# A change to a kernel

A Trainium2 kernel in Tile for eight cores. Each change is traced through the code before it is run; then its result is given, and at the end why.

## The inputs

From the reference program:

~~~python
kernel_name = 'mk_early_fusion_d1_tok_img1024_r4_4a8fe6'
~~~

The reference program's inputs, by name, type and shape, before any split over the cores:

~~~text
x: bfloat16 [16, 3, 96, 96]
txt: bfloat16 [16, 32, 256]
L0_tok_W: bfloat16 [768, 256]
L0_tok_b: bfloat16 [256]
L0_tok_cls_token: bfloat16 [1, 1, 256]
L0_tok_pos_embedding: bfloat16 [1, 37, 256]
L0_tok_gamma: bfloat16 [256]
L0_tok_beta: bfloat16 [256]
L0_attn_Wq: bfloat16 [256, 256]
L0_attn_bq: bfloat16 [256]
L0_attn_Wk: bfloat16 [256, 256]
L0_attn_bk: bfloat16 [256]
L0_attn_Wv: bfloat16 [256, 256]
L0_attn_bv: bfloat16 [256]
L0_attn_Wg: bfloat16 [256, 256]
L0_attn_bg: bfloat16 [256]
L0_attn_Wo: bfloat16 [256, 256]
L0_attn_bo: bfloat16 [256]
L0_attn_gamma: bfloat16 [256]
L0_attn_beta: bfloat16 [256]
L0_ffn_w1s: bfloat16 [256, 1024]
L0_ffn_w2s: bfloat16 [256, 1024]
L0_ffn_w3s: bfloat16 [1024, 256]
L0_ffn_W1: bfloat16 [8, 256, 1024]
L0_ffn_W2: bfloat16 [8, 256, 1024]
L0_ffn_W3: bfloat16 [8, 1024, 256]
L0_ffn_Wg: bfloat16 [256, 8]
~~~

## The kernel

This version passes the check below.

~~~python
import numpy as np
import ml_dtypes
from concourse import mybir, bass
from concourse import replica_groups as rg
from concourse.libnrt import PhysicalAddress, get_dma_mask_from_physical
BF = mybir.dt.bfloat16
F32 = mybir.dt.float32
U32 = mybir.dt.uint32
I32 = mybir.dt.int32
AF = mybir.ActivationFunctionType
OP = mybir.AluOpType
AX = mybir.AxisListType
ET = mybir.EngineType
ALL3 = ("core_a", "core_b", "hbm")
S = 69
NP = 36
NI = 37
E = 256
EPS = 1e-5
CAP = 128
CH, NCH = 92, 3
H = 64
I_ID, I_L, I_MASK, I_MEAN, I_ONE, I_PAR, I_TRI = 0, 128, 192, 261, 389, 527, 529
I_R0, I_TAB = 657, 785
I_END = 793
def input_shard_spec():
    return {"x": (ALL3, None, None, None), "txt": (ALL3, None, None)}
def _consts():
    c = np.zeros((128, I_END), np.float32)
    c[:, I_ID:I_ID + 128] = np.eye(128)
    L = np.zeros((39, 64), np.float32)
    for m in range(NP):
        L[m + 1, m] = 1.0
        L[NI, m] = 1.0
    L[0, NP] = 1.0
    L[NI + 1, NP] = 1.0
    c[:39, I_L:I_L + 64] = L
    pos = np.array([r + 1 for r in range(NP)] + [0] + list(range(NI, S)))
    t = pos[:, None]
    s = pos[None, :]
    c[:S, I_MASK:I_MASK + S] = np.where(s >= t, 0.99 ** np.maximum(s - t, 0).astype(np.float64), 0.0) * 0.25
    c[:, I_MEAN:I_MEAN + 128] = 1.0 / 256
    c[:, I_ONE:I_ONE + 138] = 1.0
    p = np.arange(128)
    c[:, I_PAR] = ((p // 16) % 2 == 0)
    c[:, I_PAR + 1] = ((p // 16) % 2 == 1)
    c[:, I_TRI:I_TRI + 128] = np.triu(np.ones((128, 128)))
    c[0, I_R0:I_R0 + 128] = 1.0
    c[0, I_TAB:I_TAB + 8] = np.arange(8) * CAP
    return c.astype(ml_dtypes.bfloat16)
def _tab():
    t = np.zeros((8, 128, 8 + NCH), np.float32)
    for r in range(8):
        for e in range(8):
            t[r, 0, e] = (e % 2) * CAP if e // 2 == r % 4 else -1.0e6
        for c in range(NCH):
            t[r, :, 8 + c] = CH * c + np.arange(128) < S * (r % 4)
    return t.astype(ml_dtypes.bfloat16)
def _phys(arm, r):
    return rg.logical_to_physical_core_id(arm.logical - arm.logical % 8 + r, arm.node_id_4)
def _target(arm, r):
    phys = _phys(arm, r)
    return PhysicalAddress.from_phys(phys, node_id=arm.node_id_4), get_dma_mask_from_physical(int(arm) % 128, int(phys) % 128)
def _incoming(arm, r):
    return bin(get_dma_mask_from_physical(int(_phys(arm, r)) % 128, int(arm) % 128)).count("1")
def kernel(tc, ins, outs):
    nc = tc.nc
    V, A, G, T, SY = nc.vector, nc.scalar, nc.gpsimd, nc.tensor, nc.sync
    out = outs[0]
    cst_d = nc.inline_tensor(_consts(), name="cst_d")
    tab_d = nc.inline_tensor(_tab(), name="tab_d")
    x = ins["x"]
    B2 = range(2)
    with tc.sbuf_pool(name="w", bufs=1) as wp, tc.sbuf_pool(name="sb", bufs=2) as sb, \
            tc.psum_pool(name="ps", bufs=1) as ps, tc.manual_schedule():
        def W(name, shape, dt=BF):
            return wp.tile(shape, dt, name=name)
        def PS(name, shape, tag, bufs, dt=F32):
            return ps.tile(shape, dt, name=name, tag=tag, bufs=bufs)
        def row1(name):
            return ins[name][:].rearrange("(o e) -> o e", o=1)
        A.preload_act_table_set("natural_log_exp_and_others")
        zt = W("zt", [128, 512])
        xt = W("xt", [112, 2, 576])
        wt = W("wt", [112, 8, E])
        brow = W("brow", [128, 5, E])
        epst = W("epst", [128, 1], F32)
        V.memset(xt[32:64].rearrange("p b w -> p (b w)").bitcast(F32), 0.0)
        V.memset(zt[:].bitcast(F32), 0.0)
        V.memset(wt[32:64].rearrange("p q e -> p (q e)").bitcast(F32), 0.0)
        V.memset(epst[:], EPS)
        V.memset(brow[:].rearrange("p a e -> p (a e)").bitcast(F32), 0.0)
        wv_ = ins["L0_tok_W"][:, :].rearrange("(c q) e -> c q e", q=16)
        def xload(c, b, eng):
            eng.dma_start(out=xt[16 * c:16 * c + 16, b].rearrange("p (h w) -> p h w", h=6),
                          in_=x[b, c].rearrange("(h p) w -> p h w", p=16))
        G.dma_start(out=wt[64:112], in_=wv_[:, 8:16])
        for c in range(3):
            for b in B2:
                xload(c, b, (SY, A)[b])
        SY.dma_start(out=wt[0:48], in_=wv_[:, 0:8])
        cst = W("cst", [128, I_END])
        R = W("R", [39, E])
        G.dma_start(out=R[0:NI], in_=ins["L0_tok_pos_embedding"][0])
        G.dma_start(out=cst[:], in_=cst_d[:, :])
        G.dma_start(out=R[NI:NI + 1], in_=row1("L0_tok_b"))
        G.dma_start(out=R[NI + 1:NI + 2], in_=ins["L0_tok_cls_token"][0])
        h = [W("h%d" % b, [S, E]) for b in B2]
        tgam = W("tgam", [101, E])
        tbet = W("tbet", [101, E])
        wr = W("wr", [128, 2, 8])
        vrow = W("vrow", [1, 2, E])
        SY.dma_start(out=tgam[:], in_=row1("L0_tok_gamma").to_broadcast([101, E]))
        SY.dma_start(out=tbet[:], in_=row1("L0_tok_beta").to_broadcast([101, E]))
        def wload(name, eng):
            t_ = W(name, [128, 2, E])
            eng.dma_start(out=t_[:], in_=ins[name][:, :].rearrange("(k p) e -> p k e", p=128))
            return t_
        wo = wload("L0_attn_Wo", SY)
        SY.dma_start(out=wr[:], in_=ins["L0_ffn_Wg"][:, :].rearrange("(k p) e -> p k e", p=128))
        wq = wload("L0_attn_Wq", SY)
        wk = wload("L0_attn_Wk", SY)
        for b in B2:
            G.dma_start(out=h[b][NI:S], in_=ins["txt"][b])
        G.dma_start(out=vrow[:, 0], in_=row1("L0_attn_gamma"))
        G.dma_start(out=vrow[:, 1], in_=row1("L0_attn_beta"))
        G.dma_start(out=brow[0:1, 4], in_=row1("L0_attn_bo"))
        for i, nm in enumerate(["bq", "bk", "bv", "bg"]):
            G.dma_start(out=brow[0:1, i], in_=row1("L0_attn_" + nm))
        wv = wload("L0_attn_Wv", SY)
        wg = wload("L0_attn_Wg", SY)
        WN = ["L0_ffn_W1", "L0_ffn_W2", "L0_ffn_W3"]
        def ffn_tiles(tag):
            return W("w1" + tag, [128, 2, 1024]), W("w2" + tag, [128, 2, 1024]), W("w3" + tag, [128, 8, E])
        def ffn_load(tiles, srcs):
            for t_, a in zip(tiles, srcs):
                SY.dma_start(out=t_[:], in_=a.rearrange("(k p) i -> p k i", p=128))
        ws = ffn_tiles("s")
        we = [ffn_tiles(str(i)) for i in range(2)]
        ffn_load(ws[0:2], [ins["L0_ffn_w%ds" % i][:, :] for i in (1, 2)])
        pid = SY.partition_id()
        mine = [[ins[n][bass.ds((pid % 4) * 2 + i, 1)].rearrange("o a b -> (o a) b") for n in WN] for i in range(2)]
        ffn_load(we[0][0:2], mine[0][0:2])
        tab = W("tab", [128, 8 + NCH])
        SY.dma_start(out=tab[:], in_=tab_d[bass.ds(pid, 1)].rearrange("o p e -> (o p) e"))
        ffn_load(we[1][0:2], mine[1][0:2])
        ffn_load([we[0][2]], [mine[0][2]])
        ident = cst[:, I_ID:I_ID + 128]
        ones = cst[:, I_ONE:I_ONE + 138]
        def warm(n, cols=512, tag="L"):
            if n:
                d = PS("dum", [128, 512], tag, 1)
                for _ in range(n):
                    T.matmul(d[:, 0:cols], zt[:, 0:128], zt[:, 0:cols], start=True, stop=True)
        def bn_(src, n, nm):
            st_ = sb.tile([n, 6], F32, name="st" + nm)
            V.bn_stats(st_[:], src)
            return st_
        def aggr(st_, n, nm):
            mv_ = sb.tile([n, 2], F32, name="mv" + nm)
            V.bn_aggr(mv_[:], st_[:])
            return mv_
        def rstd(mv_, n, nm):
            rs_ = sb.tile([n, 1], F32, name="rs" + nm)
            A.activation(rs_[:], mv_[:, 1:2], AF.Ln, bias=epst[0:n])
            A.activation(rs_[:], rs_[:], AF.Exp, scale=-0.5)
            return rs_
        mhalf = W("mhalf", [S, 1], F32)
        V.memset(mhalf[:], -0.5)
        def rstd2(mv_, nm):
            ve_ = sb.tile([S, 1], F32, name="ve" + nm)
            rs_ = sb.tile([S, 1], F32, name="rs" + nm)
            V.tensor_scalar(ve_[:], mv_[:, 1:2], EPS, None, OP.add)
            G.tensor_tensor(rs_[:], ve_[:], mhalf[:], OP.pow)
            return rs_
        def tpose(src, nm):
            pt = PS("pt" + nm, [128, 2, S + 1], "A", 2, BF)
            for k in range(2):
                T.transpose(pt[:, k, 0:S], src[:, 128 * k:128 * k + 128], ident[0:S, 0:S])
            return pt[:, :, 0:S]
        warm(9)
        V.tensor_copy(xt[64:112, 0, 0:568], xt[0:48, 0, 8:576])
        V.tensor_copy(xt[64:112, 1, 0:568], xt[0:48, 1, 8:576])
        pe_ = PS("pe", [101, E], "A", 2)
        T.matmul(pe_[0:64], cst[0:39, I_L:I_L + 64], R[:], start=True, stop=False)
        T.matmul(pe_[64:64 + NI], cst[0:39, I_L:I_L + NI], R[:], start=True, stop=False)
        for i in range(8):
            for b in B2:
                T.matmul(pe_[64 * b:64 * b + NP], xt[:, b].rearrange("p (n q) -> p n q", q=16)[:, :, i], wt[:, i], start=False, stop=(i == 7))
        pw = PS("pw", [128, 4, 128], "A", 2, BF)
        for kj in range(2):
            for ki in range(2):
                T.transpose(pw[:, 2 * kj + ki], wo[:, ki, 128 * kj:128 * kj + 128], ident)
        pm = PS("pm", [128, 24], "P", 1)
        for k in range(2):
            T.matmul(pm[:, 0:8], cst[:, I_MEAN:I_MEAN + 128], wr[:, k], start=(k == 0), stop=(k == 1))
        warm(3)
        warm(3, 256)
        woT = W("woT", [128, 2, E])
        wrf = W("wrf", [128, 2, 8], F32)
        wrp = W("wrp", [128, 2, 2, 8])
        parf = W("parf", [128, 2], F32)
        st0 = bn_(pe_[:], 101, "0")
        V.tensor_copy(parf[:], cst[:, I_PAR:I_PAR + 2])
        mv0 = aggr(st0, 101, "0")
        rs0 = rstd(mv0, 101, "0")
        A.copy(woT[:].rearrange("p a b -> p (a b)"), pw[:].rearrange("p a b -> p (a b)"))
        t0 = sb.tile([101, E], BF, name="t0")
        V.tensor_tensor(wrf[:], wr[:], pm[:, 0:8].unsqueeze(1).to_broadcast([128, 2, 8]), OP.subtract)
        V.scalar_tensor_tensor(t0[:], pe_[:], mv0[:, 0:1], tgam[:], OP.subtract, OP.mult)
        V.tensor_copy(wrp[:, 0], wrf[:])
        for b in B2:
            r = slice(64 * b, 64 * b + NI)
            V.scalar_tensor_tensor(h[b][0:NI], t0[r], rs0[r], tbet[r], OP.mult, OP.add)
        st10 = bn_(h[0][:], S, "1")
        V.tensor_tensor(wrp[:, 1], wrf[:], wrp[:, 0], OP.subtract)
        mv1 = [aggr(st10, S, "1")]
        st11 = bn_(h[1][:], S, "1")
        hT = [W("hT%d" % b, [128, 2, S]) for b in B2]
        pt = tpose(h[0], "h0")
        A.copy(hT[0][:], pt)
        rs1 = [rstd(mv1[0], S, "1")]
        warm(1)
        pt = tpose(h[1], "h1")
        warm(1)
        for ki in range(2):
            o = pm[:, 8 + 8 * ki:16 + 8 * ki]
            n = 0
            for kj in range(2):
                for z in range(2):
                    T.matmul(o, woT[:, kj, 128 * ki:128 * ki + 128], wrp[:, z, kj], start=(n == 0), stop=(n == 3))
                    n += 1
        pb = PS("pb", [128, 3, 2, 2], "sc", 2, BF)
        for vi in range(3):
            for k in range(2):
                src = brow[0:1, 4] if vi == 2 else vrow[:, vi]
                T.transpose(pb[:, vi, k, 0:1], src[:, 128 * k:128 * k + 128], ident[0:1, 0:1])
        warm(4, 256)
        mv1.append(aggr(st11, S, "1"))
        rs1.append(rstd(mv1[1], S, "1"))
        scr = W("scr", [S, 1])
        A.activation(scr[:], rs1[1][:], AF.Gelu)
        A.copy(hT[1][:], pt)
        xn = [sb.tile([S, E], BF, name="xn") for b in B2]
        xnT = [W("xnT%d" % b, [128, 2, S]) for b in B2]
        def norm1(b):
            V.tensor_scalar(xn[b][:], h[b][:], mv1[b][:, 0:1], rs1[b][:], OP.subtract, OP.mult)
            p_ = tpose(xn[b], "x%d" % b)
            warm(3, 256)
            return p_
        col = W("col", [128, 2, 2], F32)
        wwf = W("wwf", [128, 2, 2, 8], F32)
        wow = W("wow", [128, 2, 2, 2, 8])
        wog = W("wog", [128, 2, 2, E])
        boc = W("boc", [128, 2])
        pt = norm1(0)
        V.tensor_scalar(col[:], pb[:, 0:2, :, 0], 0.5, None, OP.mult)
        V.tensor_copy(boc[:], pb[:, 2, :, 0])
        V.tensor_copy(xnT[0][:], pt)
        V.tensor_scalar(xn[1][:], h[1][:], mv1[1][:, 0:1], rs1[1][:], OP.subtract, OP.mult)
        XP = W("XP", [CH, 2 * NCH, E])
        OHP = W("OHP", [CH, 2 * NCH, 8])
        Y = [W("Y%d" % i, [128, 4, E]) for i in range(2)]
        every = [W("every%d" % b, [S, 8, E]) for b in B2]
        iotaA = W("iotaA", [128, 2, 2, H])
        iotaB = W("iotaB", [S, 2, 8, H], F32)
        for p in range(2):
            G.iota(iotaA[:, p], pattern=[[CAP, 2], [1, H]], base=1 + H * p, channel_multiplier=0, allow_small_or_imprecise_dtypes=True)
        for b in B2:
            G.memset(every[b][:].rearrange("p r e -> p (r e)").bitcast(F32), 0.0)
        for p in range(2):
            G.iota(iotaB[:, p], pattern=[[CAP, 8], [1, H]], base=1 + H * p, channel_multiplier=0, allow_small_or_imprecise_dtypes=True)
        iota8 = W("iota8", [S, 8], U32)
        G.iota(iota8[:], pattern=[[1, 8]], base=0, channel_multiplier=0)
        POOL = [ET.Pool]
        coll = tc.collective(replica_groups=[list(range(8))],
                             shared_outs=[XP[:], OHP[:], Y[0][:], Y[1][:], every[0][:], every[1][:]], sems=8)
        cc = coll.__enter__()
        s_oh, s_x, s_y, s_f = cc.sems[0:2], cc.sems[2:4], cc.sems[4:6], cc.sems[6:8]
        def group(arm):
            return [arm.logical % 8 // 4 * 4 + m for m in range(4)]
        def mask_of(arm, src, ranks):
            mask_ = 0xffff
            for r in ranks:
                mask_ &= get_dma_mask_from_physical(int(_phys(arm, src)) % 128, int(_phys(arm, r)) % 128)
            return mask_
        def send(arm, ranks, sem, moves):
            pas = [_target(arm, r)[0] for r in ranks]
            pieces_ = [([src], [bass.Dst(dst, rid=pa.rid, pnc=pa.pnc, write_sem=sem.sem) for pa in pas]) for dst, src in moves]
            cc.remote_dma_fused([bass.RemoteDMATransfer(dma_engine_mask=mask_of(arm, arm.logical % 8, ranks), pieces=pieces_)])
        def arrivals(arm, senders, ranks):
            return sum(bin(mask_of(arm, r, ranks)).count("1") for r in senders)
        def send_quad(*moves):
            for arm in tc.SwitchCoreId(POOL, n=128):
                gr, me = group(arm), arm.logical % 4
                for sem, buf, src, b in moves:
                    if b is None:
                        pieces_ = [(buf[:, me], src)]
                    else:
                        pieces_, o = [], S * me
                        while o < S * (me + 1):
                            n = min(S * (me + 1), CH * (o // CH + 1)) - o
                            pieces_.append((buf[o % CH:o % CH + n, NCH * b + o // CH], src[o - S * me:o - S * me + n]))
                            o += n
                    send(arm, gr, sem, pieces_)
                for sem, buf, src, b in moves:
                    cc.wait_inc(sem, arrivals(arm, gr, gr), acquire=[buf[:] if b is None else buf[:, NCH * b:NCH * b + NCH]])
        qe = [W("qe%d" % b, [128, 2, 2, S]) for b in B2]
        kt = [W("kt%d" % b, [128, 2, S]) for b in B2]
        def qk(b):
            r = []
            for wi, w, tag in ((1, wk, "sc"), (0, wq, "B")):
                pq = PS("pq", [128, 2, S], tag, 2)
                r.append(pq)
                for m in range(2):
                    T.matmul(pq[:, m], brow[:, wi, 128 * m:128 * m + 128], ones[:, 0:S], start=True, stop=False)
                    for k in range(2):
                        T.matmul(pq[:, m], w[:, k, 128 * m:128 * m + 128], xnT[b][:, k], start=False, stop=(k == 1))
            return r
        def qsplit(b, pq):
            V.tensor_tensor(qe[b][:], pq[:].unsqueeze(1).to_broadcast([128, 2, 2, S]),
                            parf[:].unsqueeze(2).unsqueeze(3).to_broadcast([128, 2, 2, S]), OP.mult)
        pk0, pq0 = qk(0)
        pt1 = tpose(xn[1], "x1")
        A.copy(kt[0][:], pk0[:])
        pmo = pm[:, 8:24].rearrange("p (k e) -> p k e", k=2)
        for vi in range(2):
            V.tensor_tensor(wwf[:, vi], pmo, col[:, vi].unsqueeze(2).to_broadcast([128, 2, 8]), OP.mult)
        V.tensor_copy(wow[:, :, 0], wwf[:])
        V.tensor_copy(xnT[1][:], pt1)
        qsplit(0, pq0)
        pk1, pq1 = qk(1)
        A.copy(kt[1][:], pk1[:])
        mask = cst[0:S, I_MASK:I_MASK + S]
        mk = mask.unsqueeze(1).to_broadcast([S, 4, S])
        sm = [[sb.tile([S, 4, S], BF, name="sm", bufs=8) for j in range(4)] for b in B2]
        def scores(b, j, tag):
            psc = PS("psc", [S, 2, 2, S], tag, 2)
            r = slice(32 * j, 32 * j + 32)
            for m in range(2):
                T.matmul(psc[:, m], kt[b][r, m], qe[b][r, :, m], start=True, stop=True)
            return psc[:].rearrange("p m q s -> p (m q) s")
        def decay(b, j, pv_):
            V.tensor_tensor(sm[b][j][:], pv_, mk, OP.mult)
        def decay2(b, j, pv_):
            sc_ = sb.tile([S, 4, S], BF, name="scb")
            A.copy(sc_[:], pv_)
            return lambda: V.tensor_tensor(sm[b][j][:], sc_[:], mk, OP.mult)
        vt = [W("vt%d" % b, [S, E]) for b in B2]
        ge = [sb.tile([S, E], F32, name="ge") for b in B2]
        sig = [W("sig%d" % b, [S, E]) for b in B2]
        def proj1(o, b, w, bi):
            T.matmul(o, ones[:, 0:S], brow[:, bi], start=True, stop=False)
            for k in range(2):
                T.matmul(o, xnT[b][:, k], w[:, k], start=False, stop=(k == 1))
        def av(b, js):
            for j in js:
                for m in range(2):
                    for q in range(2):
                        hd = m * 8 + j * 2 + q
                        T.matmul(pr[b][:, 16 * hd:16 * hd + 16], sm[b][j][:, 2 * m + q], vt[b][:, 16 * hd:16 * hd + 16], start=True, stop=True)
        def gate1(b, pg):
            A.activation(ge[b][:], pg, AF.Tanh, scale=0.5)
            A.activation(sig[b][:], ge[b][:], AF.Identity, bias=1.0)
        for vi in (1, 0):
            for k in range(2):
                G.tensor_scalar(wog[:, vi, k], wo[:, k], col[:, vi, k:k + 1], None, OP.mult)
        p0 = scores(0, 0, "sc")
        p3 = scores(0, 3, "A")
        p1 = scores(0, 1, "sc")
        p2 = scores(0, 2, "A")
        def proj_to(b, w, bi):
            o = PS("pv", [S, E], "B", 2)
            proj1(o[:], b, w, bi)
            return o
        pv0 = proj_to(0, wv, 2)
        pg0 = proj_to(0, wg, 3)
        decay(0, 0, p0)
        d3 = decay2(0, 3, p3)
        qsplit(1, pq1)
        d2 = decay2(0, 2, p2)
        A.copy(vt[0][:], pv0[:])
        decay(0, 1, p1)
        d3()
        p0 = scores(1, 0, "sc")
        p3 = scores(1, 3, "A")
        p1 = scores(1, 1, "sc")
        p2 = scores(1, 2, "A")
        gate1(0, pg0[:])
        pv1 = proj_to(1, wv, 2)
        d2()
        V.tensor_tensor(wow[:, :, 1], wwf[:], wow[:, :, 0], OP.subtract)
        decay(1, 0, p0)
        d3 = decay2(1, 3, p3)
        d2 = decay2(1, 2, p2)
        A.copy(vt[1][:], pv1[:])
        pr = [PS("pr%d" % b, [S, E], "PL"[b], 1) for b in B2]
        av(0, (0, 1, 3, 2))
        pg1 = proj_to(1, wg, 3)
        gate1(1, pg1[:])
        decay(1, 1, p1)
        d3()
        st20 = bn_(pr[0][:], S, "2")
        d2()
        mv20 = aggr(st20, S, "2")
        rs20 = rstd2(mv20, "2")
        u = [sb.tile([S, E], BF, name="u") for b in B2]
        y = [sb.tile([S, E], BF, name="y") for b in B2]
        sigT = [W("sigT%d" % b, [128, 2, S]) for b in B2]
        yT = [W("yT%d" % b, [128, 2, S]) for b in B2]
        plg, po = [None] * 2, [None] * 2
        def proj(b):
            po[b] = PS("po", [S, E], "B", 2)
            T.matmul(po[b][:], ones[:, 0:S], brow[:, 4], start=True, stop=False)
            T.matmul(po[b][:], ident[0:S, 0:S], h[b][:], start=False, stop=False)
            for k in range(2):
                T.matmul(po[b][:], sigT[b][:, k], wog[:, 1, k], start=False, stop=False)
        def proj_y(b):
            for k in range(2):
                T.matmul(po[b][:], yT[b][:, k], wog[:, 0, k], start=False, stop=(k == 1))
        def logits(b):
            plg[b] = PS("plg", [S, 8], "sc", 2)
            for z in range(2):
                for k in range(2):
                    T.matmul(plg[b][:], boc[:, k:k + 1].to_broadcast([128, S]), wrp[:, z, k], start=(z + k == 0), stop=False)
                    T.matmul(plg[b][:], hT[b][:, k], wrp[:, z, k], start=False, stop=False)
                    T.matmul(plg[b][:], sigT[b][:, k], wow[:, 1, z, k], start=False, stop=False)
        def logits_y(b):
            for z in range(2):
                for k in range(2):
                    T.matmul(plg[b][:], yT[b][:, k], wow[:, 0, z, k], start=False, stop=(z + k == 2))
        x2 = [W("x2%d" % b, [S, E]) for b in B2]
        h2 = [W("h2%d" % b, [S, E], F32) for b in B2]
        oh = W("oh", [S, 2, 8])
        x2T = W("x2T", [128, 2, 2, S])
        mx = [sb.tile([S, 8], F32, name="mx") for b in B2]
        mi = [sb.tile([S, 8], U32, name="mi") for b in B2]
        def onehot(b):
            V.tensor_tensor(oh[:, b], iota8[:], mi[b][:, 0:1].to_broadcast([S, 8]), OP.is_equal)
        def gated(b, mv_):
            V.scalar_tensor_tensor(u[b][:], pr[b][:], mv_[:, 0:1], sig[b][:], OP.subtract, OP.mult)
        hts = W("hts", [128, 8, 2, S])
        w1s, w2s, w3s = ws
        def up(w, its, rhs, n, tag):
            pp = PS("pup", [128, len(its), n], tag[0], tag[1])
            for j, it in enumerate(its):
                for k in range(2):
                    T.matmul(pp[:, j], w[:, k, 128 * it:128 * it + 128], rhs[k], start=(k == 0), stop=(k == 1))
            return pp
        def shared_up(b, g, t1, t2):
            its = range(4 * g, 4 * g + 4)
            rhs = [x2T[:, k, b] for k in range(2)]
            return up(w1s, its, rhs, S, t1), up(w2s, its, rhs, S, t2)
        def gelu(pp, dt=BF):
            m, n = pp[0].shape[1:]
            gl = sb.tile([128, m, n], BF, name="gl%d" % (m * n), bufs=3)
            A.activation(gl[:], pp[0][:], AF.Gelu)
            return gl
        def glu(dst, pp, gl, i0=0, i1=None):
            V.tensor_tensor(dst, pp[1][:, i0:i1], gl[:, i0:i1], OP.mult)
        tri, r0 = cst[:, I_TRI:I_TRI + 128], cst[:, I_R0:I_R0 + 128]
        cn = W("cn", [CH, 8])
        q = W("q", [CH, 2, NCH, 8], F32)
        val = W("val", [CH, 2, NCH], F32)
        Sg = W("Sg", [CH, 3 * NCH, 2 * H])
        def pos_mm(b, tag):
            pp = PS("pos", [128, 2, NCH, 8], tag[0], tag[1])
            o = OHP[:, NCH * b:NCH * b + NCH]
            mm = [(pp[:], tri[0:CH], o.unsqueeze(1).to_broadcast([CH, 2, NCH, 8]))]
            mm += [(pp[:, :, d:NCH], ones[0:CH, 0:128], o[:, 0:NCH - d].unsqueeze(1).to_broadcast([CH, 2, NCH - d, 8])) for d in range(1, NCH)]
            if b:
                mm += [(pp[:], r0[0:CH], cn[:].unsqueeze(1).unsqueeze(1).to_broadcast([CH, 2, NCH, 8]))]
            mm += [(pp[:, 1], r0, tab[:, 0:8].unsqueeze(1).to_broadcast([128, NCH, 8]))]
            for i, (o_, l_, r_) in enumerate(mm):
                T.matmul(o_, l_, r_, start=(i == 0), stop=(i == len(mm) - 1))
            return pp
        def val_of(b, pp):
            o = OHP[:, NCH * b:NCH * b + NCH]
            V.scalar_tensor_tensor(q[:, b], pp[0:CH, 0], CAP + 0.5, o, OP.is_le, OP.mult)
            V.tensor_tensor(q[:, b], pp[0:CH, 1], q[:, b], OP.mult)
            V.tensor_reduce(val[:, b], q[:, b], AX.X, OP.add)
        def pick(eng, p, b):
            for c in range(NCH):
                eng.tensor_scalar(Sg[:, NCH * (p + b) + c], iotaA[0:CH, p].rearrange("p i s -> p (i s)"), val[:, b, c:c + 1], None, OP.is_equal)
        xsT = [W("xsT%d" % p, [128, 2, 2, H]) for p in range(2)]
        def gather(p):
            xs = PS("xs", [128, 2, 2, H], "A", 2)
            n = NCH * (1 + p)
            for k in range(2):
                for c in range(n):
                    T.matmul(xs[:, k].rearrange("p i s -> p (i s)"), XP[:, c, 128 * k:128 * k + 128], Sg[:, NCH * p + c], start=(c == 0), stop=(c == n - 1))
            A.copy(xsT[p][:].rearrange("p k i s -> p (k i s)"), xs[:].rearrange("p k i s -> p (k i s)"))
        ht = [[W("ht%d%d" % (p, i), [128, 8, H]) for i in range(2)] for p in range(2)]
        ys = [W("ys%d" % p, [128, E]) for p in range(2)]
        def expert_up(p, i, its=range(8)):
            rhs = [xsT[p][:, k, i] for k in range(2)]
            return up(we[i][0], its, rhs, H, ("sc", 2)), up(we[i][1], its, rhs, H, ("B", 2))
        def expert_down(p, py):
            for it in range(8):
                for i in range(2):
                    T.matmul(py[H * i:H * i + H], ht[p][i][:, it], we[i][2][:, it], start=(it == 0), stop=(it == 7))
        def own_pos(pp):
            T.matmul(pp[:], tri[0:S, 0:S], oh[:], start=True, stop=False)
            T.matmul(pp[:, 1], r0[0:CH, 0:S], cn[:], start=False, stop=False)
            for c in range(NCH):
                T.matmul(pp[:], tab[0:CH, 8 + c:9 + c].to_broadcast([CH, S]), OHP[:].rearrange("p (b c) e -> p b c e", b=2)[:, :, c], start=False, stop=(c == NCH - 1))
        own = W("own", [S, 2], F32)
        qo = W("qo", [S, 2, 8], F32)
        to = W("to", [S, 2, 8], F32)
        mxf = W("mxf", [128, 1], F32)
        mxi = W("mxi", [128, 1], I32)
        bas = W("bas", [S, 8], F32)
        G.iota(bas[:], pattern=[[CAP, 8]], base=0, channel_multiplier=0, allow_small_or_imprecise_dtypes=True)
        def own_codes(pp):
            V.scalar_tensor_tensor(qo[:], pp[:], CAP + 0.5, oh[:], OP.is_le, OP.mult)
            V.tensor_tensor(to[:], pp[:], bas[:].unsqueeze(1).to_broadcast([S, 2, 8]), OP.add)
            V.tensor_tensor(to[:], to[:], qo[:], OP.mult)
            V.tensor_reduce(own[:], to[:], AX.X, OP.add)
        ST = [W("ST%d" % i, [128, 4, S]) for i in range(3)]
        So = [W("So%d" % i, [S, 8 * H]) for i in range(3)]
        def own_sel(i, eng):
            b, p = ((0, 0), (0, 1), (1, 1))[i]
            eng.tensor_scalar(So[i][:], iotaB[:, p].rearrange("p e s -> p (e s)"), own[:, b:b + 1], None, OP.is_equal)
        def own_T(i, tag):
            pt_ = PS("pST", [128, 4, S + 1], tag[0], tag[1], BF)
            for m in range(4):
                T.transpose(pt_[:, m, 0:S], So[i][:, 128 * m:128 * m + 128], ident[0:S, 0:S])
            return pt_
        A2_, B2_, SC, P1, L1 = ("A", 2), ("B", 2), ("sc", 2), ("P", 1), ("L", 1)
        d3 = [sb.tile([S, E], BF, name="d3") for b in B2]
        def center3(b, mv_):
            V.tensor_scalar(d3[b][:], po[b][:], mv_[:, 0:1], None, OP.subtract)
        def scale3(b, rs_):
            V.tensor_scalar(x2[b][:], d3[b][:], rs_[:], None, OP.mult)
        gated(0, mv20)
        av(1, (0, 1, 3, 2))
        pt = tpose(sig[0], "s0")
        A.copy(sigT[0][:], pt)
        st21 = bn_(pr[1][:], S, "2")
        V.tensor_scalar(y[0][:], u[0][:], rs20[:], None, OP.mult)
        mv21 = aggr(st21, S, "2")
        rs21 = rstd2(mv21, "2")
        gated(1, mv21)
        proj(0)
        pt = tpose(sig[1], "s1")
        A.copy(sigT[1][:], pt)
        pt = tpose(y[0], "y0")
        A.copy(yT[0][:], pt)
        logits(0)
        proj(1)
        proj_y(0)
        logits_y(0)
        V.tensor_scalar(y[1][:], u[1][:], rs21[:], None, OP.mult)
        st30 = bn_(po[0][:], S, "3")
        pt = tpose(y[1], "y1")
        A.copy(yT[1][:], pt)
        logits(1)
        V.max(mx[0][:], plg[0][:])
        mv30 = aggr(st30, S, "3")
        V.max_index(mi[0][:], mx[0][:], plg[0][:])
        rs30 = rstd2(mv30, "3")
        onehot(0)
        send_quad((s_oh[0], OHP, oh[:, 0], 0))
        center3(0, mv30)
        proj_y(1)
        logits_y(1)
        st31 = bn_(po[1][:], S, "3")
        scale3(0, rs30)
        send_quad((s_x[0], XP, x2[0], 0))
        V.max(mx[1][:], plg[1][:])
        mv31 = aggr(st31, S, "3")
        V.max_index(mi[1][:], mx[1][:], plg[1][:])
        rs31 = rstd2(mv31, "3")
        onehot(1)
        center3(1, mv31)
        send_quad((s_oh[1], OHP, oh[:, 1], 1))
        warm(2, 512, "P")
        ptx = tpose(x2[0], "z0")
        A.copy(x2T[:, :, 0], ptx)
        A.copy(h2[0][:], po[0][:])
        warm(1, 512, "P")
        u00 = shared_up(0, 0, P1, L1)
        scale3(1, rs31)
        send_quad((s_x[1], XP, x2[1], 1))
        V.tensor_copy(we[1][2][0:1, 0, 0:1], x2[1][0:1, 0:1])
        ffn_load([we[1][2], w3s], [mine[1][2], ins["L0_ffn_w3s"][:, :]])
        ptx = tpose(x2[1], "z1")
        g00 = gelu(u00)
        A.copy(x2T[:, :, 1], ptx)
        A.copy(h2[1][:], po[1][:])
        pos0 = pos_mm(0, A2_)
        val_of(0, pos0)
        pick(V, 0, 0)
        V.tensor_scalar(cn[:], pos0[0:CH, 0, NCH - 1], float(H), None, OP.max)
        pick(G, 1, 0)
        u01 = shared_up(0, 1, SC, B2_)
        g01 = gelu(u01)
        u11 = shared_up(1, 1, SC, B2_)
        gather(0)
        g11 = gelu(u11)
        glu(hts[:, 4:8, 0], u01, g01)
        pos1 = pos_mm(1, A2_)
        glu(hts[:, 4:8, 1], u11, g11)
        val_of(1, pos1)
        e0 = expert_up(0, 0)
        pick(V, 1, 1)
        V.tensor_reduce(mxf[:], pos1[:, 0, NCH - 1], AX.X, OP.max)
        glu(hts[:, 0:4, 0], u00, g00)
        ge0 = gelu(e0)
        e1 = expert_up(0, 1)
        glu(ht[0][0][:], e0, ge0)
        V.tensor_copy(mxi[:], mxf[:])
        ge1 = gelu(e1)
        gather(1)
        u10 = shared_up(1, 0, P1, L1)
        po_ = PS("posown", [S, 2, 8], "A", 2)
        own_pos(po_)
        glu(ht[0][1][:], e1, ge1)
        own_codes(po_)
        own_sel(0, G)
        own_sel(1, G)
        g10 = gelu(u10)
        glu(hts[:, 0:4, 1], u10, g10)
        e0 = expert_up(1, 0)
        py0 = PS("py", [128, E], "A", 2)
        expert_down(0, py0)
        ge0 = gelu(e0)
        A.copy(ys[0][:], py0[:])
        send_quad((s_y[0], Y[0], ys[0][:], None))
        glu(ht[1][0][:], e0, ge0)
        own_sel(2, V)
        for g in range(2):
            e1 = expert_up(1, 1, range(4 * g, 4 * g + 4))
            ge1 = gelu(e1)
            glu(ht[1][1][:, 4 * g:4 * g + 4], e1, ge1)
        py1 = [PS("py", [128, 128], "A", 2) for k in range(2)]
        for g in range(2):
            for k in range(2):
                for it in range(4 * g, 4 * g + 4):
                    for i in range(2):
                        T.matmul(py1[k][H * i:H * i + H], ht[1][i][:, it], we[i][2][:, it, 128 * k:128 * k + 128], start=(it == 0), stop=(it == 7))
        A.copy(ys[1][:, 0:128], py1[0][:])
        V.tensor_copy(ys[1][:, 128:256], py1[1][:])
        send_quad((s_y[1], Y[1], ys[1][:], None))
        for i in range(2):
            pt = own_T(i, (P1, L1)[i])
            A.copy(ST[i][:], pt[:, :, 0:S])
        pt = own_T(2, SC)
        A.copy(ST[2][:], pt[:, :, 0:S])
        pys = PS("pys", [128, 2, 2, S], "B", 2)
        syT = W("syT", [128, 2, 2, S])
        for k in range(2):
            for it in range(8):
                T.matmul(pys[:, k], w3s[:, it, 128 * k:128 * k + 128], hts[:, it], start=(it == 0), stop=(it == 7))
        A.copy(syT[:], pys[:])
        acc = [PS("acc%d" % b, [S, E], "sc", 2) for b in B2]
        for m in range(4):
            T.matmul(acc[0][:], ST[0][:, m], Y[0][:, m], start=(m == 0), stop=False)
        for b in B2:
            for k in range(2):
                T.matmul(acc[b][:, 128 * k:128 * k + 128], syT[:, k, b], ident, start=(b == 1 and k == 0), stop=False)
        for b in B2:
            for m in range(4):
                T.matmul(acc[b][:], ST[1 + b][:, m], Y[1][:, m], start=False, stop=(m == 3))
        fin = [W("fin%d" % b, [S, E]) for b in B2]
        for b in B2:
            V.tensor_tensor(fin[b][:], acc[b][:], h2[b][:], OP.add)
        mxv = nc.values_load(mxi[96:97, 0:1], engines=[ET.PE, ET.Activation, ET.Pool, ET.SP], min_val=0, max_val=8 * S)
        with tc.If(mxv > CAP):
            ov = W("ov", [S, 2, 8], F32)
            wf = ffn_tiles("f")
            for b in B2:
                G.tensor_scalar(ov[:, b, 0:1], own[:, b:b + 1], 0.5, None, OP.is_lt)
                G.tensor_scalar(ov[:, b], oh[:, b], ov[:, b, 0:1], None, OP.mult)
            for e in range(8):
                ffn_load(wf, [ins[n][e] for n in WN])
                w1, w2, w3 = wf
                for b in B2:
                    hf = sb.tile([128, 8, S], BF, name="hf")
                    for g in range(2):
                        p1 = PS("p1", [128, 4, S], "sc", 2)
                        p2 = PS("p2", [128, 4, S], "B", 2)
                        for pp, w in ((p1, w1), (p2, w2)):
                            for j in range(4):
                                it = 4 * g + j
                                for k in range(2):
                                    T.matmul(pp[:, j], w[:, k, 128 * it:128 * it + 128], x2T[:, k, b], start=(k == 0), stop=(k == 1))
                        gl = sb.tile([128, 4, S], BF, name="glf")
                        gu = sb.tile([128, 4, S], BF, name="glu")
                        A.activation(gl[:], p1[:], AF.Gelu)
                        A.copy(gu[:], p2[:])
                        G.tensor_tensor(hf[:, 4 * g:4 * g + 4], gu[:], gl[:], OP.mult)
                    py = PS("pyf", [S, E], "L", 1)
                    for it in range(8):
                        T.matmul(py[:], hf[:, it], w3[:, it], start=(it == 0), stop=(it == 7))
                    yf = sb.tile([S, E], BF, name="yf")
                    A.mul(yf[:], py[:], ov[:, b, e:e + 1])
                    G.tensor_tensor(fin[b][:], yf[:], fin[b][:], OP.add)
        for arm in tc.SwitchCoreId(POOL, n=128):
            me = arm.logical % 8
            for b in B2:
                send(arm, [0], s_f[b], [(every[b][d:d + r1 - r0, me], fin[b][r0:r1]) for r0, r1, d in ((0, NP, 1), (NP, NI, 0), (NI, S, NI))])
            if me == 0:
                for b in B2:
                    cc.wait_inc(s_f[b], arrivals(arm, range(8), [0]), acquire=[every[b][:]])
        coll.__exit__(None, None, None)
        ov_ = out[:, :, :].rearrange("(r b) s e -> b s r e", b=2)
        for b in B2:
            SY.dma_start(out=ov_[b], in_=every[b][:])
~~~

## The check

Each version is built for the chip and then run in the instruction-level simulator with its race detector on. The run must end, and the outputs must be finite and agree with the reference within bounds. A version can fail by a data race, a semaphore race, a deadlock, NaN or inf, wrong values, a read of memory that it has not written, or a refusal by the build. The simulator fills memory that was never written with NaN and refuses most reads of bytes that still belong to an earlier tile. Tile gives a tile its slot at its first write; tiles of one tag take their slots in the order in which the code first writes them, while other ready work may be reordered; a deadlock over slots is found when the kernel is built.

## Change 1, to the kernel above

~~~diff
--- before.py
+++ after.py
@@ -80,15 +80,17 @@
         def row1(name):
             return ins[name][:].rearrange("(o e) -> o e", o=1)
         A.preload_act_table_set("natural_log_exp_and_others")
-        zt = W("zt", [128, 512])
+        zt = W("zt", [128, 256])
         xt = W("xt", [112, 2, 576])
         wt = W("wt", [112, 8, E])
         brow = W("brow", [128, 5, E])
         epst = W("epst", [128, 1], F32)
+        mhalf = W("mhalf", [S, 1], F32)
+        V.memset(wt[32:64].rearrange("p q e -> p (q e)").bitcast(F32), 0.0)
+        V.memset(zt[:].bitcast(F32), 0.0)
         V.memset(xt[32:64].rearrange("p b w -> p (b w)").bitcast(F32), 0.0)
-        V.memset(zt[:].bitcast(F32), 0.0)
-        V.memset(wt[32:64].rearrange("p q e -> p (q e)").bitcast(F32), 0.0)
         V.memset(epst[:], EPS)
+        V.memset(mhalf[:], -0.5)
         V.memset(brow[:].rearrange("p a e -> p (a e)").bitcast(F32), 0.0)
         wv_ = ins["L0_tok_W"][:, :].rearrange("(c q) e -> c q e", q=16)
         def xload(c, b, eng):
@@ -98,13 +100,13 @@
         for c in range(3):
             for b in B2:
                 xload(c, b, (SY, A)[b])
-        SY.dma_start(out=wt[0:48], in_=wv_[:, 0:8])
+        G.dma_start(out=wt[0:48], in_=wv_[:, 0:8])
         cst = W("cst", [128, I_END])
         R = W("R", [39, E])
+        G.dma_start(out=cst[:], in_=cst_d[:, :])
         G.dma_start(out=R[0:NI], in_=ins["L0_tok_pos_embedding"][0])
-        G.dma_start(out=cst[:], in_=cst_d[:, :])
-        G.dma_start(out=R[NI:NI + 1], in_=row1("L0_tok_b"))
-        G.dma_start(out=R[NI + 1:NI + 2], in_=ins["L0_tok_cls_token"][0])
+        SY.dma_start(out=R[NI:NI + 1], in_=row1("L0_tok_b"))
+        SY.dma_start(out=R[NI + 1:NI + 2], in_=ins["L0_tok_cls_token"][0])
         h = [W("h%d" % b, [S, E]) for b in B2]
         tgam = W("tgam", [101, E])
         tbet = W("tbet", [101, E])
@@ -144,12 +146,12 @@
         tab = W("tab", [128, 8 + NCH])
         SY.dma_start(out=tab[:], in_=tab_d[bass.ds(pid, 1)].rearrange("o p e -> (o p) e"))
         ffn_load(we[1][0:2], mine[1][0:2])
-        ffn_load([we[0][2]], [mine[0][2]])
         ident = cst[:, I_ID:I_ID + 128]
         ones = cst[:, I_ONE:I_ONE + 138]
         def warm(n, cols=512, tag="L"):
+            n, cols = n * (1 + cols // 512), min(cols, 256)
             if n:
-                d = PS("dum", [128, 512], tag, 1)
+                d = PS("dum", [128, 256], tag, 1)
                 for _ in range(n):
                     T.matmul(d[:, 0:cols], zt[:, 0:128], zt[:, 0:cols], start=True, stop=True)
         def bn_(src, n, nm):
@@ -165,8 +167,6 @@
             A.activation(rs_[:], mv_[:, 1:2], AF.Ln, bias=epst[0:n])
             A.activation(rs_[:], rs_[:], AF.Exp, scale=-0.5)
             return rs_
-        mhalf = W("mhalf", [S, 1], F32)
-        V.memset(mhalf[:], -0.5)
         def rstd2(mv_, nm):
             ve_ = sb.tile([S, 1], F32, name="ve" + nm)
             rs_ = sb.tile([S, 1], F32, name="rs" + nm)
@@ -182,11 +182,13 @@
         V.tensor_copy(xt[64:112, 0, 0:568], xt[0:48, 0, 8:576])
         V.tensor_copy(xt[64:112, 1, 0:568], xt[0:48, 1, 8:576])
         pe_ = PS("pe", [101, E], "A", 2)
-        T.matmul(pe_[0:64], cst[0:39, I_L:I_L + 64], R[:], start=True, stop=False)
-        T.matmul(pe_[64:64 + NI], cst[0:39, I_L:I_L + NI], R[:], start=True, stop=False)
+        T.matmul(pe_[0:64], zt[:, 0:64], zt[:], start=True, stop=False)
+        T.matmul(pe_[64:64 + NI], zt[:, 0:NI], zt[:], start=True, stop=False)
         for i in range(8):
             for b in B2:
-                T.matmul(pe_[64 * b:64 * b + NP], xt[:, b].rearrange("p (n q) -> p n q", q=16)[:, :, i], wt[:, i], start=False, stop=(i == 7))
+                T.matmul(pe_[64 * b:64 * b + NP], xt[:, b].rearrange("p (n q) -> p n q", q=16)[:, :, i], wt[:, i], start=False, stop=False)
+        T.matmul(pe_[0:64], cst[0:39, I_L:I_L + 64], R[:], start=False, stop=True)
+        T.matmul(pe_[64:64 + NI], cst[0:39, I_L:I_L + NI], R[:], start=False, stop=True)
         pw = PS("pw", [128, 4, 128], "A", 2, BF)
         for kj in range(2):
             for ki in range(2):
@@ -209,19 +211,34 @@
         V.tensor_tensor(wrf[:], wr[:], pm[:, 0:8].unsqueeze(1).to_broadcast([128, 2, 8]), OP.subtract)
         V.scalar_tensor_tensor(t0[:], pe_[:], mv0[:, 0:1], tgam[:], OP.subtract, OP.mult)
         V.tensor_copy(wrp[:, 0], wrf[:])
-        for b in B2:
+        pb = PS("pb", [128, 3, 2, 2], "sc", 2, BF)
+        for vi in range(3):
+            for k in range(2):
+                src = brow[0:1, 4] if vi == 2 else vrow[:, vi]
+                T.transpose(pb[:, vi, k, 0:1], src[:, 128 * k:128 * k + 128], ident[0:1, 0:1])
+        col = W("col", [128, 2, 2], F32)
+        for vi in range(2):
+            V.tensor_scalar(col[:, vi], pb[:, vi, :, 0], (-0.5, 0.5)[vi], None, OP.mult)
+        wog = W("wog", [128, 2, 2, E])
+        def wog_(vi):
+            for k in range(2):
+                G.tensor_scalar(wog[:, vi, k], wo[:, k], col[:, vi, k:k + 1], None, OP.mult)
+        wog_(1)
+        def h_of(b):
             r = slice(64 * b, 64 * b + NI)
             V.scalar_tensor_tensor(h[b][0:NI], t0[r], rs0[r], tbet[r], OP.mult, OP.add)
+        h_of(0)
         st10 = bn_(h[0][:], S, "1")
         V.tensor_tensor(wrp[:, 1], wrf[:], wrp[:, 0], OP.subtract)
         mv1 = [aggr(st10, S, "1")]
+        rs1 = [rstd(mv1[0], S, "1")]
+        h_of(1)
         st11 = bn_(h[1][:], S, "1")
         hT = [W("hT%d" % b, [128, 2, S]) for b in B2]
-        pt = tpose(h[0], "h0")
-        A.copy(hT[0][:], pt)
-        rs1 = [rstd(mv1[0], S, "1")]
+        pth = [None] * 2
+        pth[0] = tpose(h[0], "h0")
         warm(1)
-        pt = tpose(h[1], "h1")
+        pth[1] = tpose(h[1], "h1")
         warm(1)
         for ki in range(2):
             o = pm[:, 8 + 8 * ki:16 + 8 * ki]
@@ -230,34 +247,31 @@
                 for z in range(2):
                     T.matmul(o, woT[:, kj, 128 * ki:128 * ki + 128], wrp[:, z, kj], start=(n == 0), stop=(n == 3))
                     n += 1
-        pb = PS("pb", [128, 3, 2, 2], "sc", 2, BF)
-        for vi in range(3):
-            for k in range(2):
-                src = brow[0:1, 4] if vi == 2 else vrow[:, vi]
-                T.transpose(pb[:, vi, k, 0:1], src[:, 128 * k:128 * k + 128], ident[0:1, 0:1])
-        warm(4, 256)
-        mv1.append(aggr(st11, S, "1"))
-        rs1.append(rstd(mv1[1], S, "1"))
+        warm(2, 256)
         scr = W("scr", [S, 1])
-        A.activation(scr[:], rs1[1][:], AF.Gelu)
-        A.copy(hT[1][:], pt)
+        A.activation(scr[:], rs1[0][:], AF.Gelu)
+        for b in B2:
+            A.copy(hT[b][:], pth[b])
         xn = [sb.tile([S, E], BF, name="xn") for b in B2]
         xnT = [W("xnT%d" % b, [128, 2, S]) for b in B2]
+        wwf = W("wwf", [128, 2, 2, 8], F32)
+        wow = W("wow", [128, 2, 2, 2, 8])
+        boc = W("boc", [128, 2])
         def norm1(b):
             V.tensor_scalar(xn[b][:], h[b][:], mv1[b][:, 0:1], rs1[b][:], OP.subtract, OP.mult)
-            p_ = tpose(xn[b], "x%d" % b)
-            warm(3, 256)
-            return p_
-        col = W("col", [128, 2, 2], F32)
-        wwf = W("wwf", [128, 2, 2, 8], F32)
-        wow = W("wow", [128, 2, 2, 2, 8])
-        wog = W("wog", [128, 2, 2, E])
-        boc = W("boc", [128, 2])
-        pt = norm1(0)
-        V.tensor_scalar(col[:], pb[:, 0:2, :, 0], 0.5, None, OP.mult)
+        norm1(0)
+        mv1.append(aggr(st11, S, "1"))
         V.tensor_copy(boc[:], pb[:, 2, :, 0])
-        V.tensor_copy(xnT[0][:], pt)
-        V.tensor_scalar(xn[1][:], h[1][:], mv1[1][:, 0:1], rs1[1][:], OP.subtract, OP.mult)
+        rs1.append(rstd2(mv1[1], "1"))
+        wog_(0)
+        pt0 = tpose(xn[0], "x0")
+        warm(2, 256)
+        V.tensor_copy(xnT[0][:], pt0)
+        pmo = pm[:, 8:24].rearrange("p (k e) -> p k e", k=2)
+        for vi in range(2):
+            V.tensor_tensor(wwf[:, vi], pmo, col[:, vi].unsqueeze(2).to_broadcast([128, 2, 8]), OP.mult)
+        V.tensor_copy(wow[:, :, 0], wwf[:])
+        norm1(1)
         XP = W("XP", [CH, 2 * NCH, E])
         OHP = W("OHP", [CH, 2 * NCH, 8])
         Y = [W("Y%d" % i, [128, 4, E]) for i in range(2)]
@@ -266,10 +280,6 @@
         iotaB = W("iotaB", [S, 2, 8, H], F32)
         for p in range(2):
             G.iota(iotaA[:, p], pattern=[[CAP, 2], [1, H]], base=1 + H * p, channel_multiplier=0, allow_small_or_imprecise_dtypes=True)
-        for b in B2:
-            G.memset(every[b][:].rearrange("p r e -> p (r e)").bitcast(F32), 0.0)
-        for p in range(2):
-            G.iota(iotaB[:, p], pattern=[[CAP, 8], [1, H]], base=1 + H * p, channel_multiplier=0, allow_small_or_imprecise_dtypes=True)
         iota8 = W("iota8", [S, 8], U32)
         G.iota(iota8[:], pattern=[[1, 8]], base=0, channel_multiplier=0)
         POOL = [ET.Pool]
@@ -307,10 +317,10 @@
                     cc.wait_inc(sem, arrivals(arm, gr, gr), acquire=[buf[:] if b is None else buf[:, NCH * b:NCH * b + NCH]])
         qe = [W("qe%d" % b, [128, 2, 2, S]) for b in B2]
         kt = [W("kt%d" % b, [128, 2, S]) for b in B2]
-        def qk(b):
+        def qk(b, tk):
             r = []
-            for wi, w, tag in ((1, wk, "sc"), (0, wq, "B")):
-                pq = PS("pq", [128, 2, S], tag, 2)
+            for wi, w, tag, n in ((1, wk) + tk, (0, wq, "B", 2)):
+                pq = PS("pq", [128, 2, S], tag, n)
                 r.append(pq)
                 for m in range(2):
                     T.matmul(pq[:, m], brow[:, wi, 128 * m:128 * m + 128], ones[:, 0:S], start=True, stop=False)
@@ -320,17 +330,6 @@
         def qsplit(b, pq):
             V.tensor_tensor(qe[b][:], pq[:].unsqueeze(1).to_broadcast([128, 2, 2, S]),
                             parf[:].unsqueeze(2).unsqueeze(3).to_broadcast([128, 2, 2, S]), OP.mult)
-        pk0, pq0 = qk(0)
-        pt1 = tpose(xn[1], "x1")
-        A.copy(kt[0][:], pk0[:])
-        pmo = pm[:, 8:24].rearrange("p (k e) -> p k e", k=2)
-        for vi in range(2):
-            V.tensor_tensor(wwf[:, vi], pmo, col[:, vi].unsqueeze(2).to_broadcast([128, 2, 8]), OP.mult)
-        V.tensor_copy(wow[:, :, 0], wwf[:])
-        V.tensor_copy(xnT[1][:], pt1)
-        qsplit(0, pq0)
-        pk1, pq1 = qk(1)
-        A.copy(kt[1][:], pk1[:])
         mask = cst[0:S, I_MASK:I_MASK + S]
         mk = mask.unsqueeze(1).to_broadcast([S, 4, S])
         sm = [[sb.tile([S, 4, S], BF, name="sm", bufs=8) for j in range(4)] for b in B2]
@@ -342,10 +341,10 @@
             return psc[:].rearrange("p m q s -> p (m q) s")
         def decay(b, j, pv_):
             V.tensor_tensor(sm[b][j][:], pv_, mk, OP.mult)
-        def decay2(b, j, pv_):
-            sc_ = sb.tile([S, 4, S], BF, name="scb")
+        def decay2(b, j, pv_, eng):
+            sc_ = sb.tile([S, 4, S], BF, name="scb", bufs=4)
             A.copy(sc_[:], pv_)
-            return lambda: V.tensor_tensor(sm[b][j][:], sc_[:], mk, OP.mult)
+            return lambda: eng.tensor_tensor(sm[b][j][:], sc_[:], mk, OP.mult)
         vt = [W("vt%d" % b, [S, E]) for b in B2]
         ge = [sb.tile([S, E], F32, name="ge") for b in B2]
         sig = [W("sig%d" % b, [S, E]) for b in B2]
@@ -361,49 +360,55 @@
                         T.matmul(pr[b][:, 16 * hd:16 * hd + 16], sm[b][j][:, 2 * m + q], vt[b][:, 16 * hd:16 * hd + 16], start=True, stop=True)
         def gate1(b, pg):
             A.activation(ge[b][:], pg, AF.Tanh, scale=0.5)
+        def gate2(b):
             A.activation(sig[b][:], ge[b][:], AF.Identity, bias=1.0)
-        for vi in (1, 0):
-            for k in range(2):
-                G.tensor_scalar(wog[:, vi, k], wo[:, k], col[:, vi, k:k + 1], None, OP.mult)
-        p0 = scores(0, 0, "sc")
-        p3 = scores(0, 3, "A")
-        p1 = scores(0, 1, "sc")
-        p2 = scores(0, 2, "A")
         def proj_to(b, w, bi):
             o = PS("pv", [S, E], "B", 2)
             proj1(o[:], b, w, bi)
             return o
+        pk0, pq0 = qk(0, ("sc", 2))
         pv0 = proj_to(0, wv, 2)
+        A.copy(kt[0][:], pk0[:])
+        qsplit(0, pq0)
+        pt1 = tpose(xn[1], "x1")
+        A.copy(xnT[1][:], pt1)
+        A.copy(vt[0][:], pv0[:])
+        p0 = scores(0, 0, "sc")
+        p2 = scores(0, 2, "A")
         pg0 = proj_to(0, wg, 3)
+        pk1, pq1 = qk(1, ("L", 1))
+        p1 = scores(0, 1, "sc")
+        p3 = scores(0, 3, "A")
         decay(0, 0, p0)
-        d3 = decay2(0, 3, p3)
+        d2 = decay2(0, 2, p2, G)
+        d2()
+        A.copy(kt[1][:], pk1[:])
         qsplit(1, pq1)
-        d2 = decay2(0, 2, p2)
-        A.copy(vt[0][:], pv0[:])
+        d3 = decay2(0, 3, p3, V)
+        gate1(0, pg0[:])
         decay(0, 1, p1)
         d3()
+        pv1 = proj_to(1, wv, 2)
         p0 = scores(1, 0, "sc")
+        p2 = scores(1, 2, "A")
+        p1 = scores(1, 1, "sc")
         p3 = scores(1, 3, "A")
-        p1 = scores(1, 1, "sc")
-        p2 = scores(1, 2, "A")
-        gate1(0, pg0[:])
-        pv1 = proj_to(1, wv, 2)
+        d2 = decay2(1, 2, p2, G)
         d2()
-        V.tensor_tensor(wow[:, :, 1], wwf[:], wow[:, :, 0], OP.subtract)
+        A.copy(vt[1][:], pv1[:])
+        d3 = decay2(1, 3, p3, V)
         decay(1, 0, p0)
-        d3 = decay2(1, 3, p3)
-        d2 = decay2(1, 2, p2)
-        A.copy(vt[1][:], pv1[:])
+        gate2(0)
         pr = [PS("pr%d" % b, [S, E], "PL"[b], 1) for b in B2]
-        av(0, (0, 1, 3, 2))
+        av(0, (0, 2, 1, 3))
         pg1 = proj_to(1, wg, 3)
         gate1(1, pg1[:])
+        st20 = bn_(pr[0][:], S, "2")
         decay(1, 1, p1)
+        mv20 = aggr(st20, S, "2")
         d3()
-        st20 = bn_(pr[0][:], S, "2")
-        d2()
-        mv20 = aggr(st20, S, "2")
         rs20 = rstd2(mv20, "2")
+        V.tensor_tensor(wow[:, :, 1], wwf[:], wow[:, :, 0], OP.subtract)
         u = [sb.tile([S, E], BF, name="u") for b in B2]
         y = [sb.tile([S, E], BF, name="y") for b in B2]
         sigT = [W("sigT%d" % b, [128, 2, S]) for b in B2]
@@ -437,8 +442,10 @@
         mi = [sb.tile([S, 8], U32, name="mi") for b in B2]
         def onehot(b):
             V.tensor_tensor(oh[:, b], iota8[:], mi[b][:, 0:1].to_broadcast([S, 8]), OP.is_equal)
-        def gated(b, mv_):
-            V.scalar_tensor_tensor(u[b][:], pr[b][:], mv_[:, 0:1], sig[b][:], OP.subtract, OP.mult)
+        def center(dst, src, mv_):
+            A.activation(dst[:], src[:], AF.Identity, bias=mv_[:, 0:1], scale=-1.0)
+        def gated(b, rs_):
+            V.scalar_tensor_tensor(y[b][:], u[b][:], rs_[:], sig[b][:], OP.mult, OP.mult)
         hts = W("hts", [128, 8, 2, S])
         w1s, w2s, w3s = ws
         def up(w, its, rhs, n, tag):
@@ -528,29 +535,28 @@
             return pt_
         A2_, B2_, SC, P1, L1 = ("A", 2), ("B", 2), ("sc", 2), ("P", 1), ("L", 1)
         d3 = [sb.tile([S, E], BF, name="d3") for b in B2]
-        def center3(b, mv_):
-            V.tensor_scalar(d3[b][:], po[b][:], mv_[:, 0:1], None, OP.subtract)
         def scale3(b, rs_):
-            V.tensor_scalar(x2[b][:], d3[b][:], rs_[:], None, OP.mult)
-        gated(0, mv20)
-        av(1, (0, 1, 3, 2))
+            V.tensor_scalar(x2[b][:], d3[b][:], rs_[:], -1.0, OP.mult, OP.mult)
+        center(u[0], pr[0], mv20)
+        av(1, (0, 2, 1, 3))
+        gate2(1)
         pt = tpose(sig[0], "s0")
         A.copy(sigT[0][:], pt)
+        gated(0, rs20)
         st21 = bn_(pr[1][:], S, "2")
-        V.tensor_scalar(y[0][:], u[0][:], rs20[:], None, OP.mult)
         mv21 = aggr(st21, S, "2")
         rs21 = rstd2(mv21, "2")
-        gated(1, mv21)
+        center(u[1], pr[1], mv21)
         proj(0)
         pt = tpose(sig[1], "s1")
+        pty = tpose(y[0], "y0")
+        A.copy(yT[0][:], pty)
         A.copy(sigT[1][:], pt)
-        pt = tpose(y[0], "y0")
-        A.copy(yT[0][:], pt)
         logits(0)
-        proj(1)
         proj_y(0)
         logits_y(0)
-        V.tensor_scalar(y[1][:], u[1][:], rs21[:], None, OP.mult)
+        proj(1)
+        gated(1, rs21)
         st30 = bn_(po[0][:], S, "3")
         pt = tpose(y[1], "y1")
         A.copy(yT[1][:], pt)
@@ -559,9 +565,9 @@
         mv30 = aggr(st30, S, "3")
         V.max_index(mi[0][:], mx[0][:], plg[0][:])
         rs30 = rstd2(mv30, "3")
+        center(d3[0], po[0], mv30)
         onehot(0)
         send_quad((s_oh[0], OHP, oh[:, 0], 0))
-        center3(0, mv30)
         proj_y(1)
         logits_y(1)
         st31 = bn_(po[1][:], S, "3")
@@ -572,7 +578,7 @@
         V.max_index(mi[1][:], mx[1][:], plg[1][:])
         rs31 = rstd2(mv31, "3")
         onehot(1)
-        center3(1, mv31)
+        center(d3[1], po[1], mv31)
         send_quad((s_oh[1], OHP, oh[:, 1], 1))
         warm(2, 512, "P")
         ptx = tpose(x2[0], "z0")
@@ -582,8 +588,8 @@
         u00 = shared_up(0, 0, P1, L1)
         scale3(1, rs31)
         send_quad((s_x[1], XP, x2[1], 1))
-        V.tensor_copy(we[1][2][0:1, 0, 0:1], x2[1][0:1, 0:1])
-        ffn_load([we[1][2], w3s], [mine[1][2], ins["L0_ffn_w3s"][:, :]])
+        V.tensor_copy(we[0][2][0:1, 0, 0:1], x2[1][0:1, 0:1])
+        ffn_load([we[0][2], we[1][2], w3s], [mine[0][2], mine[1][2], ins["L0_ffn_w3s"][:, :]])
         ptx = tpose(x2[1], "z1")
         g00 = gelu(u00)
         A.copy(x2T[:, :, 1], ptx)
@@ -593,6 +599,8 @@
         pick(V, 0, 0)
         V.tensor_scalar(cn[:], pos0[0:CH, 0, NCH - 1], float(H), None, OP.max)
         pick(G, 1, 0)
+        for p in range(2):
+            G.iota(iotaB[:, p], pattern=[[CAP, 8], [1, H]], base=1 + H * p, channel_multiplier=0, allow_small_or_imprecise_dtypes=True)
         u01 = shared_up(0, 1, SC, B2_)
         g01 = gelu(u01)
         u11 = shared_up(1, 1, SC, B2_)
~~~

### Trace

1. The hunks in order.
- Setup: `zt` shrinks to [128, 256], the memsets are reordered, and `mhalf` moves up.
- Loads: `wt[0:48]` and `cst` now go through G, and the two single rows of `R` through SY.
- `we[0][2]` is no longer loaded early. `warm` issues 256-column matmuls.
- Embedding: zero matmuls open `pe_`, and the `cst`/`R` matmuls close it.
- `pb`, `col` and `wog` move up, with `col[:, 0]` now -0.5. `rs1[1]` comes from `rstd2`, and the `hT[0]` copy moves later.
- The block after `iotaA` loses two `G.memset(every[b]...)` and two `iotaB` iotas.
- Attention: `qk(b, tk)` puts `pk1` on tag L, `decay2` takes an engine, `scb` gets 4 buffers, and `gate2` is split off.
- Normalisation: `center` on ScalarE gives mean minus source, `gated` uses `rs`, and `scale3` multiplies by -1.
- Loads again: `we[0][2]` is loaded after `x2[1]`. `iotaB` reappears after `pick(G, 1, 0)`.

2. Setup. Do the new `zt` operands fit? `zt[:, 0:64]` is K=128, M=64 and `zt[:]` is N=256, matching `pe_[0:64]` of [101, 256]. The second matmul has M=37 at partitions 64..100. `zt` is memset before either. For `warm`, n=9, cols=512 gives 18 matmuls of 256 columns; n=3, cols=256 gives 3. The tile is 256 fp32 = 1 KiB, inside one bank.

3. Does `pe_` accumulate correctly? The two `start=True` matmuls cover quadrants 0-1 and 2-3. The Trainium skill's PSUM page says the first matmul clears the bits of the bank over the quadrants it writes, so the second does not clear the first group's. The products at i=0, i=3 and i=7 add onto 0:36 and 64:100. The last two add `cst`/`R` over all 64 and 37 rows. Rows 36 and 100 (cls) and the unused rows get zero plus that. The sum equals the old one.

4. `wt` and `xt`. `V.memset(wt[32:64])` overlaps `wt[0:48]` in 32:48, but both are tracked writes in traced order, so the load lands later. Rows 48:64 stay zero. `xt` columns read are at most 16*35+7 = 567, and the shift writes 0:568.

5. `pb` on "sc". It is written from `vrow`, `brow` and `ident`, all loaded. `col[:, vi]` takes [128, 2] from one PSUM input. `boc` is copied before `qk(0)`. `wog_(1)` and `wog_(0)` read `wo` and `col`, both SBUF, so GpSimd may read them. `rstd2` reads `mhalf`, memset in the setup. `rs1` has two tiles of one tag with two buffers.

6. Is the sign consistent? `center` gives u = mean - pr, so y = -(normalised)*sig. Every use of `yT` goes with `wog[:, 0]` or `wow[:, 0]`, both built from `col[:, 0]` = -0.5. `sigT` goes with index 1 at +0.5. `d3` = mean - po, and `scale3` multiplies by `rs` and -1. Signs cancel.

7. Can the slots deadlock? Tag A:
- `pe`, `pw`, `pth0`, `pth1`, `pt0`, `pt1`, p2, p3.
- `pt0` needs `hT[0]` copied. ScalarE does that after Gelu on `rs1[0]`, which does not depend on `pt0`.
- p2 needs `xnT[0]` copied by V; p3 needs `xnT[1]` copied by A. Both precede.

Tag B:
- `pq0`, `pv0`, `pg0`, `pq1`, `pv1`, `pg1`, `po0`, `po1`.
- `pg0` waits `qsplit(0)`, `pq1` waits the `vt[0]` copy, and `pv1` and `pg1` wait `gate1(0)` and `qsplit(1)`, in whichever order these free the slots. Each is ready before PE reaches the waiter.

Tag L: `dum`, `pk1`, `pr[1]`; `pk1` is released by `A.copy(kt[1][:], pk1[:])` before `av(1)`. Tag sc: score tile p0 of batch 1 waits `decay(0, 0)`. No cycle appears.

8. Later order. `y0` reuses the slot of `s0`, freed by `A.copy(sigT[0][:], pt)`; `y1` comes after the `yT[0]` and `sigT[1]` copies, which have freed both slots. The variable `pt` still names the `s1` tile because `y0` is held in `pty`. `wow[:, :, 1]` is written before `logits(0)`. `sm[1][2]`, now written by GpSimd from SBUF operands, comes before `av(1)`.

9. Moved loads. `we[0][2]` is written by a one-element V copy, then by SY DMA; its first reader is `expert_down(0, py0)`, later in the text. `iotaB` is written after `pick(G, 1, 0)` and first read by `own_sel(0, G)`, later. `w3s` still loads third. These are ordered.

10. The removed memset. Who now writes `every[b]`? Of the two removed loops only `iotaB` returns; no printed line of the new version memsets `every`. The remaining writes come from `send(arm, [0], s_f[b], ...)`, whose only target rank is 0. For core 0, each sender r writes rows 1..36, row 0 and rows 37..68 of column r: 36 + 1 + 32 = 69 rows for 8 ranks. On core 0 the tile is therefore full, and `wait_inc(s_f[b], ...)` acquires it under `if me == 0`.

11. What of cores 1, 4 and 7? Their arms send and wait for nothing on `s_f`; no sender names them. After `coll.__exit__`, every core runs `SY.dma_start(out=ov_[b], in_=every[b][:])`, outside any arm. On core 1 that reads all 69*8*256 elements of each `every[b]`, none ever written. The old memset supplied zeros there. Listing a tile in `shared_outs` stores nothing in it; `XP` and `Y` are likewise listed, but their senders fill each group member before the acquire. The memory holds the NaN fill, and the DMA copies it into `out`.

12. Does anything excuse the read? The check names a read of memory that a version has not written as a failure, and asks for finite outputs. Whether outputs of ranks other than 0 are inspected is not printed; the zeros in the earlier version show only that they need not match the reference. The read happens on any schedule, and no branch guards it.

13. Weighing. The rearranged compute, signs and slots close. The fault is the final DMA on the seven non-root cores, certain on every schedule and at the end of the run. It reads `every` never written, with NaN in `out` as its consequence. The forecast is a failure by an unwritten read, with NaN as the alternative label and some chance that only core 0 is judged.

Verdict before the run: it reads memory that it has not written, or goes out of bounds (chance of passing: 22 in 100).

### Result

The version read memory that it had not written, or went out of bounds.

~~~text
concourse.bass_interp.WorkerFailure: Worker process crashed during simulation: 2 (exit code 1), 3 (exit code 1), 4 (exit code 1)
Worker 2 raised RuntimeError: Attempt to read data for sbuf tensor every0_343 (id: 66) accessed memory that's uninitialized
(The other workers' errors are in this exception's `raised`, and on stderr.)
~~~

## Trying a fix

Steps 10 and 11 found this: worker 2 is a core other than 0, and `every0_343` is `every[0]`, read by the last `SY.dma_start`. The missing fill must return for both `every` tiles, before `coll.__enter__()`, so that it cannot overwrite rows arriving on core 0.

~~~diff
--- before.py
+++ after.py
@@ -281,4 +281,6 @@
         for p in range(2):
             G.iota(iotaA[:, p], pattern=[[CAP, 2], [1, H]], base=1 + H * p, channel_multiplier=0, allow_small_or_imprecise_dtypes=True)
+        for b in B2:
+            G.memset(every[b][:].rearrange("p r e -> p (r e)").bitcast(F32), 0.0)
         iota8 = W("iota8", [S, 8], U32)
         G.iota(iota8[:], pattern=[[1, 8]], base=0, channel_multiplier=0)
~~~

Every core now writes all 69 rows of both tiles before the collective opens, so the last DMA reads zeros on seven cores and the received rows on core 0. The moved `iotaB` and all other rearrangements stay. No space is added. The remaining risk is a fault hidden until now: values shifted by the new rounding in `center` and `gated`, or a routing choice that flips. The run reached the last DMA, which weighs for passing. Chance of passing: 87 in 100.

The patched version passed the check.

The patched version passed, so the missing fill was the only fault that this check saw; it was not run on a chip. The patch cures the fault: every byte of both tiles is written again, and no wait is loosened. It gives up one part of the change, taking the `every` memsets out of the GpSimd stream. A `V.memset` of both tiles before `coll.__enter__()` would keep that part.

## Why change 1 failed

The rule that decides is the check's own: a version can fail by a read of memory that it has not written, and the simulator refuses most such reads, this DMA's among them. Before the change, the two GpSimd memsets protected the final DMA on the cores that no send names. Membership in `shared_outs` stores no data. On a chip core 0's result would be complete; the others would output leftover SBUF bytes instead of zeros. Whether anything uses those is not printed (not run).

The trace in hindsight. The forecast was right. Steps 10 and 11 decided it: they found the missing memset, the `[0]` rank list and the unguarded DMA. Step 11 is false in "the DMA copies it into `out`", and step 13 repeats it with "NaN in `out` as its consequence": the simulator refused the read itself, so worker 2 stopped before that copy. Step 7's "ready before PE reaches the waiter" is a guess about timing; PE may simply wait there. Step 1 is false in saying that `cst` now goes through G: the earlier kernel already loaded it there, and the change only puts it ahead of `R[0:NI]`. Steps 1 and 6 shorten `col[:, 0]` to -0.5; it is gamma times -0.5, and the sign argument holds.

The result answers step 13's doubt whether only core 0 is judged only in part: a refused read on worker 2 fails the run, whether or not that core's output is compared. The failing run got past the build, where a deadlock over slots would have been found, so step 7's conclusion stands. The patched version keeps the same sign changes, and its pass bears step 6 out.

To carry over. When a change moves or drops a memset of a tile that remote sends fill, check on each core that still reads the tile whether the sends that name it fill every byte that it reads; here the cores outside the rank list depended on the memset.
